# A change to a kernel

A Trainium2 kernel in Tile for eight cores. Each change is traced through the code before it is run; then its result is given, and at the end why.

## The inputs

From the reference program:

~~~python
kernel_name = 'mk_conv_seq_d1_conv_nchw512_b19259'
_drawn_inputs = setup_float32
def setup_float32(seed: int = 0):
    np.random.seed(seed)
    _w = jnp.asarray
    def _rec_inputs():
        import jax
        import jax.numpy as jnp
        _gk = jax.random.key(0)
        x = 7.22e-05 + 1 * jax.random.normal(jax.random.fold_in(_gk, 1), (16, 512, 32, 32), jnp.float32)
        return x
    x = _rec_inputs()
    def _L0_conv_setup():
        import jax, jax.numpy as jnp
        import numpy as np
        C = 512
        NUM_HEADS = 8
        HEAD_DIM = C // NUM_HEADS
        GROUPS = 32
        EPS = 1e-05
        def _group_norm(x, w, b):
            N, Cc, H, W = x.shape
            xg = x.reshape(N, GROUPS, Cc // GROUPS, H, W)
            mean = xg.mean(axis=(2, 3, 4), keepdims=True)
            var = xg.var(axis=(2, 3, 4), keepdims=True)
            xg = (xg - mean) * jax.lax.rsqrt(var + EPS)
            return xg.reshape(N, Cc, H, W) * w[None, :, None, None] + b[None, :, None, None]
        key = jax.random.key(0)
        ks = jax.random.split(key, 7)
        N, H, W = (16, 32, 32)
        x = jax.random.normal(ks[0], (N, C, H, W), dtype=jnp.float32)
        norm_w = jax.random.normal(ks[1], (C,), dtype=jnp.float32) * 0.02 + 1.0
        norm_b = jax.random.normal(ks[2], (C,), dtype=jnp.float32) * 0.02
        qkv_w = jax.random.normal(ks[3], (3 * C, C), dtype=jnp.float32) * (1.0 / np.sqrt(C))
        qkv_b = jax.random.normal(ks[4], (3 * C,), dtype=jnp.float32) * 0.02
        proj_w = jax.random.normal(ks[5], (C, C), dtype=jnp.float32) * (1.0 / np.sqrt(C))
        proj_b = jax.random.normal(ks[6], (C,), dtype=jnp.float32) * 0.02
        return {'x': x, 'norm_w': norm_w, 'norm_b': norm_b, 'qkv_w': qkv_w, 'qkv_b': qkv_b, 'proj_w': proj_w, 'proj_b': proj_b}
    _L0_conv_all = _L0_conv_setup()
    _L0_conv_in = {k: v for k, v in _L0_conv_all.items() if k in ('norm_w', 'norm_b', 'qkv_w', 'qkv_b', 'proj_w', 'proj_b', )}
    del _L0_conv_all
    return {
        "x": x,
        "L0_conv_norm_w": _L0_conv_in["norm_w"],
        "L0_conv_norm_b": _L0_conv_in["norm_b"],
        "L0_conv_qkv_w": _L0_conv_in["qkv_w"],
        "L0_conv_qkv_b": _L0_conv_in["qkv_b"],
        "L0_conv_proj_w": _L0_conv_in["proj_w"],
        "L0_conv_proj_b": _L0_conv_in["proj_b"],
    }
def setup_float32(seed=0):
    import zlib
    import numpy as np
    out = dict(_drawn_inputs(seed))
    spreads = {}
    factors = {'L0_conv_norm_w': 8.0,
     'L0_conv_qkv_b': 2.894,
     'L0_conv_proj_b': 21.776,
     'L0_conv_norm_b': 2.891}
    for name, (base, spread) in spreads.items():
        noise = np.random.default_rng([zlib.crc32(name.encode()), seed]).standard_normal(out[name].shape)
        drawn = base * np.exp(spread * noise) if base else spread * noise
        out[name] = jnp.asarray(drawn.astype(out[name].dtype))
    for name, factor in factors.items():
        out[name] = (out[name] * factor).astype(out[name].dtype)
    return out
def setup_inputs():
    return {k: jnp.asarray(v).astype(jnp.bfloat16) for k, v in setup_float32(0).items()}
~~~

## The kernel

This version passes the check below.

~~~python
import numpy as np
import concourse.bass as bass
from concourse import mybir
from concourse.libnrt import (
    PhysicalAddress,
    get_dma_mask_from_physical,
    logical_to_physical_core_id,
)
F16 = mybir.dt.float16
BF16 = mybir.dt.bfloat16
F32 = mybir.dt.float32
AF = mybir.ActivationFunctionType
ALU = mybir.AluOpType
AX = mybir.AxisListType
ENG = mybir.EngineType
NB = 2
C = 512
S = 1024
CHUNKS = {0: ((0, 512), (512, 512)), 1: ((0, 512), (512, 256), (768, 256))}
XCH = 256
NP = 4
NT = 8
LAG = 6
EPS = 1e-5
def input_shard_spec():
    return {"x": (("core_a", "core_b", "hbm"), None, None, None)}
def _constants():
    t = np.zeros((128, 128 + 128 + 4), np.float32)
    t[:, :128] = np.eye(128)
    for p in range(128):
        g = p // 16
        t[p, 128 + g * 16:128 + (g + 1) * 16] = 1.0 / 16.0
    for p in range(128):
        if p % 64 < 4:
            t[p, 256 + p % 64] = 1.0
    return t
class _Kernel:
    def __init__(self, tc, ins, outs):
        self.tc, self.nc = tc, tc.nc
        self.ins = ins
        self.out = outs[0][:, :, :, :].rearrange("n c h w -> n c (h w)")
    def setup(self, stack):
        tc, nc, ins = self.tc, self.nc, self.ins
        pool = stack.enter_context(tc.sbuf_pool(name="main", bufs=1))
        self.pool = pool
        self.ps_s = stack.enter_context(tc.psum_pool(name="ps_s", bufs=2))
        self.ps_r = stack.enter_context(tc.psum_pool(name="ps_r", bufs=4))
        self.raw = stack.enter_context(tc.sbuf_pool(name="raw", bufs=1))
        x = ins["x"][:, :, :, :].rearrange("n (t p) h w -> n p t (h w)", p=128)
        self.xb = [pool.tile([128, 4, S], BF16, name=f"xb{b}") for b in range(NB)]
        self.h = [pool.tile([128, 4, S], F16, name=f"h{b}") for b in range(NB)]
        self.wqkv = pool.tile([128, 4, 3 * C], F16, name="wqkv")
        self.wproj = pool.tile([128, 4, C], F16, name="wproj")
        self.q = [[pool.tile([128, S], F16, name=f"q{b}{p}") for p in range(NP)] for b in range(NB)]
        self.k = [[pool.tile([128, S], F16, name=f"k{b}{p}") for p in range(NP)] for b in range(NB)]
        self.v = [pool.tile([128, NT, 8, 65], F16, name=f"v{b}") for b in range(NB)]
        self.recv = [pool.tile([128, 7, 4 * XCH], BF16, name=f"recv{i}") for i in range(2)]
        self.nx = 0
        tab = pool.tile([128, 260], BF16, name="tab")
        nc.scalar.dma_start(out=tab[:], in_=nc.inline_tensor(_constants().astype(mybir.dt.np(BF16)), name="tab_const")[:, :])
        for t in range(4):
            nc.sync.dma_start(out=self.xb[0][:, t, :], in_=x[0, :, t, :])
        rows = pool.tile([24, 128], BF16, name="rows")
        for i, (nm, n) in enumerate((("L0_conv_norm_w", 4), ("L0_conv_norm_b", 4), ("L0_conv_proj_b", 4), ("L0_conv_qkv_b", 12))):
            nc.gpsimd.dma_start(out=rows[4 * i:4 * i + n, :], in_=ins[nm][:].rearrange("(t p) -> t p", p=128))
        wr = self.wr = self.raw.tile([128, 12, C], BF16, name="wr")
        wp = self.wp = self.raw.tile([128, 4, C], BF16, name="wp")
        wsrc = ins["L0_conv_qkv_w"][:, :].rearrange("(t p) c -> p t c", p=128)
        for sl in (slice(0, 8, 4), slice(8, 12), slice(1, 8, 4), slice(2, 8, 4), slice(3, 8, 4)):
            nc.sync.dma_start(out=wr[:, sl, :], in_=wsrc[:, sl, :])
        for t in range(0, 4, 2):
            nc.sync.dma_start(out=self.xb[1][:, t:t + 2, :], in_=x[1, :, t:t + 2, :])
        nc.sync.dma_start(out=wp[:], in_=ins["L0_conv_proj_w"][:, :].rearrange("(t p) c -> p t c", p=128))
        self.ident_b = tab[:, 0:128]
        self.ident_h = pool.tile([128, 128], F16, name="ident_h")
        self.gmat = pool.tile([128, 128], F32, name="gmat")
        self.ones = pool.tile([128, 128], BF16, name="ones")
        self.mask = pool.tile([128, 4], F32, name="mask")
        self.mt = [pool.tile([128, 128], BF16, name=f"mt{i}") for i in range(2)]
        self.nh = pool.tile([128, 4], F32, name="nh")
        warm = pool.tile([128, 1], F32, name="warm")
        self.scr = self.raw.tile([128, S], BF16, name="scr")
        self.vec = pool.tile([128, 24], F32, name="vec")
        self.qb8 = pool.tile([128, 4], F32, name="qb8")
        self.bv = pool.tile([128, 4], F16, name="bv")
        self.pbias = pool.tile([128, 4], F32, name="pbias")
        with tc.manual_schedule(engines={ENG.PE, ENG.DVE, ENG.Activation, ENG.Pool}):
            nc.gpsimd.memset(self.nh[:], -0.5)
            nc.scalar.activation(warm[:], self.nh[:, 0:1], AF.Exp)
            nc.gpsimd.memset(self.ones[:], 1.0)
            for i in range(2):
                nc.gpsimd.memset(self.mt[i][:], 0.0)
                nc.gpsimd.memset(self.v[i][:, :, :, 64:65], 1.0)
            nc.gpsimd.tensor_copy(self.gmat[:], tab[:, 128:256])
            nc.gpsimd.tensor_copy(self.mask[:], tab[:, 256:260])
            nc.gpsimd.tensor_copy(self.ident_h[:], tab[:, :128])
            self.begin_stats(0)
            self.act_stat(0, 1, 0), self.act_stat(0, 1, 1)
            self.bn(0, 0, 0), self.bn(0, 0, 1), self.bn_end(0, 0)
            self.bn(0, 2, 0), self.bn(0, 2, 1), self.bn_end(0, 2)
            vp = self.ps_r.tile([128, 24], BF16, name="vp", tag="r")
            nc.tensor.transpose(vp[:], rows[:], self.ident_b[:24, :24])
            nc.vector.tensor_copy(self.vec[:], vp[:])
            self.bn_neg(0, 1)
            self.bn(0, 3, 0), self.bn(0, 3, 1), self.bn_end(0, 3)
            self.wt(wr, 0, self.wqkv), self.wt(wr, 4, self.wqkv)
            self.group(0)
            self.group2(0)
            self.group3(0)
            for t, eng in ((0, nc.vector), (2, nc.scalar), (1, nc.vector), (3, nc.vector)):
                self.hnorm(0, t, eng)
            nc.vector.tensor_scalar(self.qb8[:], self.vec[:, 12:16], 0.125, None, op0=ALU.mult)
        self.ptp = stack.enter_context(tc.sbuf_pool(name="ptp", bufs=2))
        self.wk = stack.enter_context(tc.sbuf_pool(name="wk", bufs=2))
    def wt(self, src, o, dst):
        nc = self.nc
        pw = self.ps_r.tile([128, 4, 128], BF16, name="pw", tag="r")
        for t in range(4):
            nc.tensor.transpose(pw[:, t, :], src[:, o, t * 128:(t + 1) * 128], self.ident_b)
        nc.scalar.copy(dst[:, :, o * 128:(o + 1) * 128], pw[:])
    def f_pbias(self):
        nc = self.nc
        nc.vector.tensor_copy(self.bv[:], self.vec[:, 20:24])
        pb = self.ps_r.tile([128, 4], F32, name="pb", tag="r")
        for o in range(4):
            for t in range(4):
                nc.tensor.matmul(pb[:, o:o + 1], lhsT=self.wproj[:, t, o * 128:(o + 1) * 128], rhs=self.bv[:, t:t + 1], start=(t == 0), stop=(t == 3))
        nc.vector.tensor_tensor(self.pbias[:], pb[:], self.vec[:, 8:12], op=ALU.add)
    def begin_stats(self, b):
        pool = self.pool
        if b == 0:
            self.st, self.mv, self.gs, self.var, self.rs, self.sc, self.sh = ({} for _ in range(7))
        self.st[b] = pool.tile([128, 4, 2, 6], F32, name=f"st{b}")
        self.mv[b] = pool.tile([128, 4, 3], F32, name=f"mv{b}")
        self.gs[b] = pool.tile([128, 4, 3], F32, name=f"gs{b}")
        for nm, dst in (("var", self.var), ("rs", self.rs), ("sc", self.sc), ("sh", self.sh)):
            dst[b] = pool.tile([128, 4], F32, name=f"{nm}{b}")
    def bn(self, b, t, i):
        self.nc.vector.bn_stats(self.st[b][:, t, i, :], self.xb[b][:, t, i * 512:(i + 1) * 512])
    def act_stat(self, b, t, i):
        func, scale = ((AF.Identity, 1.0 / S), (AF.Square, 1.0 / 32.0))[i]
        self.nc.scalar.activation(self.scr[:], self.xb[b][:, t, :], func, scale=scale, accum_out=self.mv[b][:, t, i:i + 1])
    def bn_end(self, b, t):
        nc, mv = self.nc, self.mv[b]
        nc.vector.bn_aggr(mv[:, t, 0:2], self.st[b][:, t, :, :])
        nc.vector.scalar_tensor_tensor(mv[:, t, 1:2], mv[:, t, 0:1], mv[:, t, 0:1], mv[:, t, 1:2], op0=ALU.mult, op1=ALU.add)
        self.bn_neg(b, t)
    def bn_neg(self, b, t):
        mv = self.mv[b]
        self.nc.vector.tensor_scalar(mv[:, t, 2:3], mv[:, t, 0:1], -1.0, None, op0=ALU.mult)
    def group(self, b):
        gp = self.ps_r.tile([128, 12], F32, name="gp", tag="r")
        self.nc.tensor.matmul(gp[:], lhsT=self.gmat[:], rhs=self.mv[b][:].rearrange("p t k -> p (t k)"), start=True, stop=True)
        self.gp = gp
    def group2(self, b):
        nc, gs, var = self.nc, self.gs[b], self.var[b]
        nc.vector.tensor_copy(gs[:].rearrange("p t k -> p (t k)"), self.gp[:])
        for t in range(4):
            nc.vector.scalar_tensor_tensor(var[:, t:t + 1], gs[:, t, 0:1], gs[:, t, 2:3], gs[:, t, 1:2], op0=ALU.mult, op1=ALU.add)
        nc.vector.tensor_scalar(var[:], var[:], 0.0, EPS, op0=ALU.max, op1=ALU.add)
        nc.gpsimd.tensor_tensor(self.rs[b][:], var[:], self.nh[:], op=ALU.pow)
    def group3(self, b):
        nc, gs, sc, sh = self.nc, self.gs[b], self.sc[b], self.sh[b]
        nc.vector.tensor_tensor(sc[:], self.rs[b][:], self.vec[:, 0:4], op=ALU.mult)
        nc.vector.tensor_tensor(sh[:], gs[:, :, 0], sc[:], op=ALU.mult)
        nc.vector.tensor_tensor(sh[:], self.vec[:, 4:8], sh[:], op=ALU.subtract)
    def hnorm(self, b, t, eng):
        sc, sh = self.sc[b][:, t:t + 1], self.sh[b][:, t:t + 1]
        if eng is self.nc.scalar:
            eng.activation(self.h[b][:, t, :], self.xb[b][:, t, :], AF.Identity, scale=sc, bias=sh)
        else:
            eng.tensor_scalar(self.h[b][:, t, :], self.xb[b][:, t, :], sc, sh, op0=ALU.mult, op1=ALU.add)
    def f_qk(self, kind, b, p, half):
        nc = self.nc
        ps = self.ps_r.tile([128, 512], F32, name="ps_qk", tag="r")
        o = p if kind == "q" else 4 + p
        sl = slice(half * 512, half * 512 + 512)
        for t in range(4):
            nc.tensor.matmul(ps[:], lhsT=self.wqkv[:, t, o * 128:(o + 1) * 128], rhs=self.h[b][:, t, sl], start=(t == 0), stop=(t == 3))
        if kind == "q":
            nc.scalar.activation(self.q[b][p][:, sl], ps[:], AF.Identity, bias=self.qb8[:, p:p + 1], scale=0.125)
        else:
            nc.scalar.copy(self.k[b][p][:, sl], ps[:])
    def f_v(self, b, tt):
        nc = self.nc
        ps = self.ps_r.tile([128, 512], F32, name="ps_v", tag="r")
        for t in range(4):
            nc.tensor.matmul(ps[:], lhsT=self.h[b][:, t, tt * 128:(tt + 1) * 128], rhs=self.wqkv[:, t, 1024:1536], start=(t == 0), stop=(t == 3))
        nc.scalar.copy(self.v[b][:, tt, :, 0:64], ps[:].rearrange("p (h d) -> p h d", d=64))
    def f_mt(self, j):
        nc = self.nc
        nt = self.jobs[j][3]
        ps = self.ps_r.tile([128, 128], F32, name="ps_mt", tag="r")
        nc.tensor.matmul(ps[:], lhsT=self.mt[j % 2][:], rhs=self.ident_b, start=True, stop=True)
        ms = self.wk.tile([128, 128], BF16, name="ms")
        nc.scalar.copy(ms[:], ps[:])
        r = self.wk.tile([128, 4, 128], BF16, name="rrow", bufs=3)
        for i in range(nt):
            nc.vector.tensor_scalar(r[:, i, :], ms[:], self.mask[:, i:i + 1], None, op0=ALU.mult)
        self.r[j] = r
    def f_pv(self, j, hd):
        nc = self.nc
        b, c, p, nt, _ = self.jobs[j]
        pt = self.pt[j][hd]
        ps = self.ps_r.tile([128, 4, 65], F32, name="ps_pv", tag="r")
        for i in range(nt):
            for t in range(NT):
                nc.tensor.matmul(ps[:, i, :], lhsT=pt[:, t, i * 128:(i + 1) * 128], rhs=self.v[b][:, t, 2 * p + hd, :], start=(t == 0), stop=(t == NT - 1))
        rc = self.wk.tile([128, 4], F32, name=f"rc{hd}")
        nc.vector.reciprocal(rc[:, :nt], ps[:, :nt, 64])
        if hd == 0:
            self.on[j] = self.wk.tile([128, 4, 128], F16, name="on")
        nc.vector.tensor_tensor(self.on[j][:, :nt, hd * 64:hd * 64 + 64], ps[:, :nt, 0:64], rc[:, :nt].unsqueeze(2).to_broadcast([128, nt, 64]), op=ALU.mult)
    def f_ot(self, j):
        nc = self.nc
        b, c, p, nt, _ = self.jobs[j]
        w = nt * 128
        if p == 0:
            self.ot[b, c] = self.wk.tile([128, 4, 512], F16, name="ot")
        ps = self.ps_r.tile([128, 512], F16, name="ps_ot", tag="r")
        for i in range(nt):
            nc.tensor.transpose(ps[:, i * 128:(i + 1) * 128], self.on[j][:, i, :], self.ident_h[:])
        nc.scalar.copy(self.ot[b, c][:, p, :w], ps[:, :w])
    def f_proj(self, b, c, o):
        nc = self.nc
        c0, w = CHUNKS[b][c]
        if o == 0:
            self.y[b, c] = [self.wk.tile([128, 4, XCH], BF16, name="y", bufs=3) for _ in range(w // XCH)]
        ps = self.ps_r.tile([128, 512], F32, name="ps_y", tag="r")
        for p in range(4):
            nc.tensor.matmul(ps[:, :w], lhsT=self.wproj[:, p, o * 128:(o + 1) * 128], rhs=self.ot[b, c][:, p, :w], start=(p == 0), stop=(p == 3))
        for e, y in enumerate(self.y[b, c]):
            sl = slice(e * XCH, (e + 1) * XCH)
            nc.vector.scalar_tensor_tensor(y[:, o, :], ps[:, sl], self.pbias[:, o:o + 1], self.xb[b][:, o, c0 + e * XCH:c0 + (e + 1) * XCH], op0=ALU.add, op1=ALU.add)
        if o == 3:
            for e, y in enumerate(self.y[b, c]):
                self.exchange(b, c0 + e * XCH, y)
    def f_last_a(self, b, c, p):
        nc = self.nc
        c0, w = CHUNKS[b][c]
        if p == 0:
            self.acc = [self.ps_s.tile([128, S], F32, name="ps_s", tag="s") for _ in range(2)]
        for o in range(4):
            nc.tensor.matmul(self.acc[o // 2][:, (o % 2) * 512:(o % 2) * 512 + w], lhsT=self.wproj[:, p, o * 128:(o + 1) * 128], rhs=self.ot[b, c][:, p, :w], start=(p == 0), stop=(p == 3))
    def f_last_b(self, b, c):
        nc = self.nc
        c0, w = CHUNKS[b][c]
        y = self.wk.tile([128, 4, XCH], BF16, name="y", bufs=3)
        for o in range(4):
            nc.vector.scalar_tensor_tensor(y[:, o, :], self.acc[o // 2][:, (o % 2) * 512:(o % 2) * 512 + w], self.pbias[:, o:o + 1], self.xb[b][:, o, c0:c0 + w], op0=ALU.add, op1=ALU.add)
        self.exchange(b, c0, y)
    def exchange(self, b, s0, y):
        tc, nc = self.tc, self.nc
        recv = self.recv[self.nx % 2]
        self.nx += 1
        view = lambda n: self.out[n, :, s0:s0 + XCH].rearrange("(t p) s -> p t s", p=128)
        with tc.collective(replica_groups=[list(range(8))], shared_outs=[recv[:]], sems=7, alternate_barrier_sems=True) as cc:
            for arm in tc.SwitchCoreId([ENG.Pool, ENG.SP], n=128):
                rank = arm.logical % 8
                base = arm.logical - rank
                phys = lambda r: logical_to_physical_core_id(base + r, 0)
                mask = lambda r: get_dma_mask_from_physical(phys(r), phys(0))
                if rank == 0:
                    cc.wait_entry_barrier(synchronizes=[recv[:]])
                    nc.sync.dma_start(out=view(b), in_=y[:])
                    for r in range(1, 8):
                        cc.wait_inc(cc.sems[r - 1], bin(mask(r)).count("1"), acquire=[recv[:, r - 1, :]])
                        nc.sync.dma_start(out=view(2 * r + b), in_=recv[:, r - 1, :].rearrange("p (t s) -> p t s", t=4))
                else:
                    dst = PhysicalAddress.from_phys(phys(0), node_id=0)
                    cc.remote_dma(
                        recv[:, rank - 1, :],
                        y[:].rearrange("p t s -> p (t s)"),
                        remote_sem=cc.sems[rank - 1],
                        pid=dst.pnc,
                        routing_id=dst.rid,
                        dma_engine_mask=mask(rank),
                    )
    def step(self, n):
        nc = self.nc
        nsteps = len(self.steps)
        s_units, t_units = ([], []), ([], [])
        after = []
        if n < nsteps:
            j, i = self.steps[n]
            b, c, p, nt, s0 = self.jobs[j]
            q, k = self.q[b][p], self.k[b][p]
            for hd in range(2):
                r = slice(hd * 64, hd * 64 + 64)
                ps = self.ps_s.tile([128, S], F32, name="ps_s", tag="s")
                for half in range(2):
                    s_units[hd].append(lambda ps=ps, r=r, half=half: nc.tensor.matmul(
                        ps[:, half * 512:half * 512 + 512],
                        lhsT=q[r, s0 + i * 128:s0 + i * 128 + 128],
                        rhs=k[r, half * 512:half * 512 + 512], start=True, stop=True))
                after.append(lambda ps=ps, hd=hd: nc.vector.tensor_reduce(
                    self.mt[j % 2][:, hd * 64 + i:hd * 64 + i + 1], ps[:], axis=AX.X, op=ALU.max, negate=True))
        m = n - LAG
        exps = []
        if 0 <= m < nsteps:
            jt, it = self.steps[m]
            bt, ct, p_t, nt_t, st = self.jobs[jt]
            w = nt_t * 128
            per = 512 // w
            if it == 0:
                self.pt[jt] = [self.ptp.tile([128, NT, w], BF16, name=f"pt{hd}") for hd in range(2)]
            qt, kt = self.q[bt][p_t], self.k[bt][p_t]
            rr = self.r[jt]
            for u, hd in ((0, 1), (0, 0), (1, 1), (1, 0)):
                t0 = (2 * it + u) * per
                r = slice(hd * 64, hd * 64 + 64)
                ps = self.ps_r.tile([128, per, w], F32, name="ps_t", tag="r")
                for e in range(per):
                    t = t0 + e
                    t_units[hd].append(lambda ps=ps, r=r, t=t, e=e: nc.tensor.matmul(
                        ps[:, e, :], lhsT=kt[r, t * 128:(t + 1) * 128], rhs=qt[r, st:st + w], start=True, stop=False))
                    t_units[hd].append(lambda ps=ps, r=r, e=e, nt_t=nt_t: nc.tensor.matmul(
                        ps[:, e, :], lhsT=self.ones[r, :], rhs=rr[r, :nt_t, :].rearrange("p a b -> p (a b)"), start=False, stop=True))
                exps.append(lambda ps=ps, t0=t0, hd=hd: nc.scalar.activation(self.pt[jt][hd][:, t0:t0 + per, :], ps[:], AF.Exp))
        lane0 = s_units[0] + t_units[0]
        lane1 = t_units[1] + s_units[1]
        for a in range(max(len(lane0), len(lane1))):
            for lane in (lane0, lane1):
                if a < len(lane):
                    lane[a]()
        for f in after:
            f()
        for f in exps:
            f()
    def run(self):
        tc, nc = self.tc, self.nc
        self.jobs = [(b, c, p, CHUNKS[b][c][1] // 128, CHUNKS[b][c][0]) for b in range(NB) for c in range(len(CHUNKS[b])) for p in range(NP)]
        self.steps = [(j, i) for j, job in enumerate(self.jobs) for i in range(job[3])]
        first = {}
        for n, (j, i) in enumerate(self.steps):
            first.setdefault(j, n)
        nj = len(self.jobs)
        self.r, self.pt, self.on, self.ot, self.y = {}, {}, {}, {}, {}
        tasks = []
        QK, PV, OT, MT = 1060, 265, 66, 60
        add = lambda lo, hi, ns, f: tasks.append((lo, hi, len(tasks), ns, f))
        wr, wp = self.wr, self.wp
        X = 21
        for o in (8, 9, 10, 11):
            add(0, 1, 264, lambda o=o: self.wt(wr, o, self.wqkv))
        for p in range(1, 4):
            for o in (p, 4 + p):
                add(0, 4 * p - 3, 264, lambda o=o: self.wt(wr, o, self.wqkv))
        for o in range(4):
            add(7 + o, 7 + o, 264, lambda o=o: self.wt(wp, o, self.wproj))
        add(12, 12, 100, self.f_pbias)
        for j, (b, c, p, nt, s0) in enumerate(self.jobs):
            need = first[j] - (2 if j else 1)
            lo = -1 if b == 0 else X
            if c == 0:
                for kind, half in (("q", 0), ("k", 0), ("k", 1)):
                    add(lo, need, QK, lambda kind=kind, b=b, p=p, half=half: self.f_qk(kind, b, p, half))
            elif c == 1:
                add(lo, need, QK, lambda b=b, p=p: self.f_qk("q", b, p, 1))
            if c == 0 and p == 0:
                for t in range(NT):
                    add(lo if b else 0, first[j] + 4 + LAG - 1 - (NT - t) // 2, QK, lambda b=b, t=t: self.f_v(b, t))
            e = first[j] + nt
            add(e, e, MT, lambda j=j: self.f_mt(j))
            e += LAG
            add(e, e, PV * nt, lambda j=j: self.f_pv(j, 0))
            e += nt // 4
            add(e, e, PV * nt, lambda j=j: self.f_pv(j, 1))
            add(e + 1, e + 1, OT * nt, lambda j=j: self.f_ot(j))
            if j >= nj - NP:
                add(e + 1, e + 2, 132 * 4, lambda b=b, c=c, p=p: self.f_last_a(b, c, p))
                if p == NP - 1:
                    add(e + 1, e + 2, 0, lambda b=b, c=c: self.f_last_b(b, c))
            elif p == NP - 1:
                for o in range(4):
                    add(e + 2 + o, e + 4 + o, 264 * nt, lambda b=b, c=c, o=o: self.f_proj(b, c, o))
        self.begin_stats(1)
        for t in range(2):
            add(8 + 3 * t, 8 + 3 * t, 0, lambda t=t: self.bn(1, t, 0))
            add(10 + 3 * t, 10 + 3 * t, 0, lambda t=t: (self.bn(1, t, 1), self.bn_end(1, t)))
            for i in range(2):
                add(8 + 3 * t + 2 * i, 8 + 3 * t + 2 * i, 0, lambda t=t, i=i: self.act_stat(1, 2 + t, i))
        add(15, 15, 0, lambda: [self.bn_neg(1, t) for t in (2, 3)])
        add(16, 16, 0, lambda: self.group(1))
        add(17, 17, 0, lambda: self.group2(1))
        add(18, 18, 0, lambda: self.group3(1))
        for t in range(4):
            add(18, 18, 0, lambda t=t: self.hnorm(1, t, nc.gpsimd))
        last = max(t[1] for t in tasks)
        pending = sorted(tasks, key=lambda t: (t[1], t[2]))
        with tc.manual_schedule(engines={ENG.PE, ENG.DVE, ENG.Activation, ENG.Pool}):
            for n in range(-1, last + 1):
                if n >= 0:
                    self.step(n)
                spent, rest = 0, []
                budget = 1900 if n < LAG else 1600
                for t in pending:
                    lo, hi, _, ns, f = t
                    if lo <= n and (hi <= n or (spent + ns <= budget and n >= 0)):
                        f()
                        spent += ns
                    else:
                        rest.append(t)
                pending = rest
        assert not pending
def kernel(tc, ins, outs):
    from contextlib import ExitStack
    with ExitStack() as stack:
        kern = _Kernel(tc, ins, outs)
        kern.setup(stack)
        kern.run()
~~~

## The check

Each version is built for the chip and then run in the instruction-level simulator with its race detector on. The run must end, and the outputs must be finite and agree with the reference within bounds. A version can fail by a data race, a semaphore race, a deadlock, NaN or inf, wrong values, a read of memory that it has not written, or a refusal by the build. The simulator fills memory that was never written with NaN and refuses most reads of bytes that still belong to an earlier tile. Tile gives a tile its slot at its first write; tiles of one tag take their slots in the order in which the code first writes them, while other ready work may be reordered; a deadlock over slots is found when the kernel is built. The race detector takes semaphore waits and drains, with what follows from them, as order. Queue order serves between TensorE's matmuls and transposes, except in the row-tile case below; on another engine it does not order a compute instruction's write after an earlier compute instruction's read, whatever the distance. It also counts as data races, when nothing orders them, two engines on one PSUM bank and 32-partition quadrant, reads included; two matmuls from different row tiles of one tiling mode into one bank and quadrant; and two Pool instructions in which different Q7 cores both read or both write the same 16 partitions, the cores being counted from each operand's start partition. A wait on an engine's compute instruction covers its earlier compute instructions. Most reads of SBUF or PSUM bytes last written under another tensor's name are refused, padding included.

## Change 1, to the kernel above

~~~diff
--- before.py
+++ after.py
@@ -18,9 +18,9 @@
 S = 1024
 CHUNKS = {0: ((0, 512), (512, 512)), 1: ((0, 512), (512, 256), (768, 256))}
 XCH = 256
-NP = 4
+NQ = 2
 NT = 8
-LAG = 6
+LAG = 10
 EPS = 1e-5
 def input_shard_spec():
     return {"x": (("core_a", "core_b", "hbm"), None, None, None)}
@@ -31,8 +31,8 @@
         g = p // 16
         t[p, 128 + g * 16:128 + (g + 1) * 16] = 1.0 / 16.0
     for p in range(128):
-        if p % 64 < 4:
-            t[p, 256 + p % 64] = 1.0
+        if p % 32 < 4:
+            t[p, 256 + p % 32] = 1.0
     return t
 class _Kernel:
     def __init__(self, tc, ins, outs):
@@ -43,44 +43,52 @@
         tc, nc, ins = self.tc, self.nc, self.ins
         pool = stack.enter_context(tc.sbuf_pool(name="main", bufs=1))
         self.pool = pool
-        self.ps_s = stack.enter_context(tc.psum_pool(name="ps_s", bufs=2))
+        self.ps_s = stack.enter_context(tc.psum_pool(name="ps_s", bufs=4))
         self.ps_r = stack.enter_context(tc.psum_pool(name="ps_r", bufs=4))
-        self.raw = stack.enter_context(tc.sbuf_pool(name="raw", bufs=1))
+        self.ptp = stack.enter_context(tc.sbuf_pool(name="ptp", bufs=2))
+        self.wk = stack.enter_context(tc.sbuf_pool(name="wk", bufs=2))
         x = ins["x"][:, :, :, :].rearrange("n (t p) h w -> n p t (h w)", p=128)
         self.xb = [pool.tile([128, 4, S], BF16, name=f"xb{b}") for b in range(NB)]
-        self.h = [pool.tile([128, 4, S], F16, name=f"h{b}") for b in range(NB)]
+        h = pool.tile([128, 4, S], F16, name="h")
+        self.h = [h, h]
         self.wqkv = pool.tile([128, 4, 3 * C], F16, name="wqkv")
         self.wproj = pool.tile([128, 4, C], F16, name="wproj")
-        self.q = [[pool.tile([128, S], F16, name=f"q{b}{p}") for p in range(NP)] for b in range(NB)]
-        self.k = [[pool.tile([128, S], F16, name=f"k{b}{p}") for p in range(NP)] for b in range(NB)]
+        self.q = [[pool.tile([128, S], F16, name=f"q{b}{p}") for p in range(4)] for b in range(NB)]
+        self.k = [[pool.tile([128, S], F16, name=f"k{b}{p}") for p in range(4)] for b in range(NB)]
         self.v = [pool.tile([128, NT, 8, 65], F16, name=f"v{b}") for b in range(NB)]
-        self.recv = [pool.tile([128, 7, 4 * XCH], BF16, name=f"recv{i}") for i in range(2)]
-        self.nx = 0
+        self.recv = pool.tile([128, 7, 4 * XCH], BF16, name="recv")
         tab = pool.tile([128, 260], BF16, name="tab")
         nc.scalar.dma_start(out=tab[:], in_=nc.inline_tensor(_constants().astype(mybir.dt.np(BF16)), name="tab_const")[:, :])
         for t in range(4):
             nc.sync.dma_start(out=self.xb[0][:, t, :], in_=x[0, :, t, :])
-        rows = pool.tile([24, 128], BF16, name="rows")
-        for i, (nm, n) in enumerate((("L0_conv_norm_w", 4), ("L0_conv_norm_b", 4), ("L0_conv_proj_b", 4), ("L0_conv_qkv_b", 12))):
-            nc.gpsimd.dma_start(out=rows[4 * i:4 * i + n, :], in_=ins[nm][:].rearrange("(t p) -> t p", p=128))
-        wr = self.wr = self.raw.tile([128, 12, C], BF16, name="wr")
-        wp = self.wp = self.raw.tile([128, 4, C], BF16, name="wp")
+        rows = pool.tile([20, 128], BF16, name="rows")
+        for i, (nm, s0) in enumerate((("L0_conv_norm_w", 0), ("L0_conv_norm_b", 0), ("L0_conv_proj_b", 0), (None, 0), ("L0_conv_qkv_b", 2 * C))):
+            if nm:
+                nc.gpsimd.dma_start(out=rows[4 * i:4 * i + 4, :], in_=ins[nm][s0:s0 + C].rearrange("(t p) -> t p", p=128))
+        qb = ins["L0_conv_qkv_b"][0:C].rearrange("(q g a d) -> q a g d", q=2, g=4, a=2)
+        for Q in range(NQ):
+            nc.gpsimd.dma_start(out=rows[12 + 2 * Q:14 + 2 * Q, :].rearrange("a (g d) -> a g d", g=4), in_=qb[Q])
+        wr = self.wr = self.ptp.tile([128, NT, 512], BF16, name="wr", tag="pt2")
+        wv = self.wv = self.ptp.tile([128, NT, 512], BF16, name="wv", tag="pt3")
         wsrc = ins["L0_conv_qkv_w"][:, :].rearrange("(t p) c -> p t c", p=128)
-        for sl in (slice(0, 8, 4), slice(8, 12), slice(1, 8, 4), slice(2, 8, 4), slice(3, 8, 4)):
-            nc.sync.dma_start(out=wr[:, sl, :], in_=wsrc[:, sl, :])
+        for a in (0, 4):
+            nc.sync.dma_start(out=wr[:, a:a + 2, :], in_=wsrc[:, a:a + 2, :])
+        nc.sync.dma_start(out=wv[:, 0:4, :], in_=wsrc[:, 8:12, :])
+        for a in (2, 6):
+            nc.sync.dma_start(out=wr[:, a:a + 2, :], in_=wsrc[:, a:a + 2, :])
         for t in range(0, 4, 2):
             nc.sync.dma_start(out=self.xb[1][:, t:t + 2, :], in_=x[1, :, t:t + 2, :])
-        nc.sync.dma_start(out=wp[:], in_=ins["L0_conv_proj_w"][:, :].rearrange("(t p) c -> p t c", p=128))
+        nc.sync.dma_start(out=wv[:, 4:8, :], in_=ins["L0_conv_proj_w"][:, :].rearrange("(t p) c -> p t c", p=128))
         self.ident_b = tab[:, 0:128]
         self.ident_h = pool.tile([128, 128], F16, name="ident_h")
         self.gmat = pool.tile([128, 128], F32, name="gmat")
         self.ones = pool.tile([128, 128], BF16, name="ones")
         self.mask = pool.tile([128, 4], F32, name="mask")
-        self.mt = [pool.tile([128, 128], BF16, name=f"mt{i}") for i in range(2)]
+        self.mt = [pool.tile([128, 2, 4, 4], BF16, name=f"mt{i}") for i in range(2)]
         self.nh = pool.tile([128, 4], F32, name="nh")
         warm = pool.tile([128, 1], F32, name="warm")
-        self.scr = self.raw.tile([128, S], BF16, name="scr")
-        self.vec = pool.tile([128, 24], F32, name="vec")
+        self.scr = pool.tile([128, S], BF16, name="scr")
+        self.vec = pool.tile([128, 20], F32, name="vec")
         self.qb8 = pool.tile([128, 4], F32, name="qb8")
         self.bv = pool.tile([128, 4], F16, name="bv")
         self.pbias = pool.tile([128, 4], F32, name="pbias")
@@ -98,29 +106,37 @@
             self.act_stat(0, 1, 0), self.act_stat(0, 1, 1)
             self.bn(0, 0, 0), self.bn(0, 0, 1), self.bn_end(0, 0)
             self.bn(0, 2, 0), self.bn(0, 2, 1), self.bn_end(0, 2)
-            vp = self.ps_r.tile([128, 24], BF16, name="vp", tag="r")
-            nc.tensor.transpose(vp[:], rows[:], self.ident_b[:24, :24])
+            vp = self.ps_r.tile([128, 20], BF16, name="vp", tag="r")
+            nc.tensor.transpose(vp[:], rows[:], self.ident_b[:20, :20])
             nc.vector.tensor_copy(self.vec[:], vp[:])
             self.bn_neg(0, 1)
             self.bn(0, 3, 0), self.bn(0, 3, 1), self.bn_end(0, 3)
-            self.wt(wr, 0, self.wqkv), self.wt(wr, 4, self.wqkv)
+            for o in (0, 1, 4, 5):
+                self.wt_qk(o)
             self.group(0)
             self.group2(0)
             self.group3(0)
-            for t, eng in ((0, nc.vector), (2, nc.scalar), (1, nc.vector), (3, nc.vector)):
+            for t, eng in ((2, nc.gpsimd), (0, nc.vector), (1, nc.vector), (3, nc.vector)):
                 self.hnorm(0, t, eng)
             nc.vector.tensor_scalar(self.qb8[:], self.vec[:, 12:16], 0.125, None, op0=ALU.mult)
-        self.ptp = stack.enter_context(tc.sbuf_pool(name="ptp", bufs=2))
-        self.wk = stack.enter_context(tc.sbuf_pool(name="wk", bufs=2))
-    def wt(self, src, o, dst):
+    def wt(self, o, src, dst):
         nc = self.nc
         pw = self.ps_r.tile([128, 4, 128], BF16, name="pw", tag="r")
         for t in range(4):
-            nc.tensor.transpose(pw[:, t, :], src[:, o, t * 128:(t + 1) * 128], self.ident_b)
+            nc.tensor.transpose(pw[:, t, :], src[:, t * 128:(t + 1) * 128], self.ident_b)
         nc.scalar.copy(dst[:, :, o * 128:(o + 1) * 128], pw[:])
+    def wt_qk(self, o):
+        nc = self.nc
+        pw = self.ps_r.tile([128, 4, 2, 2, 32], BF16, name="pw", tag="r")
+        for t in range(4):
+            nc.tensor.transpose(pw[:, t].rearrange("p h a d -> p (h a d)"), self.wr[:, o, t * 128:(t + 1) * 128], self.ident_b)
+        c0 = (o // 2) * 256 + (o % 2) * 64
+        for a in range(2):
+            dst = self.wqkv[:, :, c0 + a * 128:c0 + a * 128 + 64].rearrange("p t (h d) -> p t h d", d=32)
+            nc.scalar.copy(dst, pw[:, :, :, a, :])
     def f_pbias(self):
         nc = self.nc
-        nc.vector.tensor_copy(self.bv[:], self.vec[:, 20:24])
+        nc.vector.tensor_copy(self.bv[:], self.vec[:, 16:20])
         pb = self.ps_r.tile([128, 4], F32, name="pb", tag="r")
         for o in range(4):
             for t in range(4):
@@ -151,10 +167,9 @@
     def group(self, b):
         gp = self.ps_r.tile([128, 12], F32, name="gp", tag="r")
         self.nc.tensor.matmul(gp[:], lhsT=self.gmat[:], rhs=self.mv[b][:].rearrange("p t k -> p (t k)"), start=True, stop=True)
-        self.gp = gp
+        self.nc.vector.tensor_copy(self.gs[b][:].rearrange("p t k -> p (t k)"), gp[:])
     def group2(self, b):
         nc, gs, var = self.nc, self.gs[b], self.var[b]
-        nc.vector.tensor_copy(gs[:].rearrange("p t k -> p (t k)"), self.gp[:])
         for t in range(4):
             nc.vector.scalar_tensor_tensor(var[:, t:t + 1], gs[:, t, 0:1], gs[:, t, 2:3], gs[:, t, 1:2], op0=ALU.mult, op1=ALU.add)
         nc.vector.tensor_scalar(var[:], var[:], 0.0, EPS, op0=ALU.max, op1=ALU.add)
@@ -191,36 +206,37 @@
         nc = self.nc
         nt = self.jobs[j][3]
         ps = self.ps_r.tile([128, 128], F32, name="ps_mt", tag="r")
-        nc.tensor.matmul(ps[:], lhsT=self.mt[j % 2][:], rhs=self.ident_b, start=True, stop=True)
+        nc.tensor.matmul(ps[:], lhsT=self.mtw[j][:], rhs=self.ident_b, start=True, stop=True)
         ms = self.wk.tile([128, 128], BF16, name="ms")
         nc.scalar.copy(ms[:], ps[:])
         r = self.wk.tile([128, 4, 128], BF16, name="rrow", bufs=3)
         for i in range(nt):
             nc.vector.tensor_scalar(r[:, i, :], ms[:], self.mask[:, i:i + 1], None, op0=ALU.mult)
         self.r[j] = r
-    def f_pv(self, j, hd):
-        nc = self.nc
-        b, c, p, nt, _ = self.jobs[j]
-        pt = self.pt[j][hd]
+    def f_pv(self, j, g):
+        nc = self.nc
+        b, c, Q, nt, _ = self.jobs[j]
+        pt = self.pt[j][g]
         ps = self.ps_r.tile([128, 4, 65], F32, name="ps_pv", tag="r")
         for i in range(nt):
             for t in range(NT):
-                nc.tensor.matmul(ps[:, i, :], lhsT=pt[:, t, i * 128:(i + 1) * 128], rhs=self.v[b][:, t, 2 * p + hd, :], start=(t == 0), stop=(t == NT - 1))
-        rc = self.wk.tile([128, 4], F32, name=f"rc{hd}")
+                nc.tensor.matmul(ps[:, i, :], lhsT=pt[:, t, i * 128:(i + 1) * 128], rhs=self.v[b][:, t, 4 * Q + g, :], start=(t == 0), stop=(t == NT - 1))
+        rc = self.wk.tile([128, 4], F32, name=f"rc{g % 2}")
         nc.vector.reciprocal(rc[:, :nt], ps[:, :nt, 64])
-        if hd == 0:
-            self.on[j] = self.wk.tile([128, 4, 128], F16, name="on")
-        nc.vector.tensor_tensor(self.on[j][:, :nt, hd * 64:hd * 64 + 64], ps[:, :nt, 0:64], rc[:, :nt].unsqueeze(2).to_broadcast([128, nt, 64]), op=ALU.mult)
-    def f_ot(self, j):
-        nc = self.nc
-        b, c, p, nt, _ = self.jobs[j]
+        e = g // 2
+        if g % 2 == 0:
+            self.on[j, e] = self.wk.tile([128, 4, 128], F16, name="on")
+        nc.vector.tensor_tensor(self.on[j, e][:, :nt, (g % 2) * 64:(g % 2) * 64 + 64], ps[:, :nt, 0:64], rc[:, :nt].unsqueeze(2).to_broadcast([128, nt, 64]), op=ALU.mult)
+    def f_ot(self, j, e):
+        nc = self.nc
+        b, c, Q, nt, _ = self.jobs[j]
         w = nt * 128
-        if p == 0:
+        if Q == 0 and e == 0:
             self.ot[b, c] = self.wk.tile([128, 4, 512], F16, name="ot")
         ps = self.ps_r.tile([128, 512], F16, name="ps_ot", tag="r")
         for i in range(nt):
-            nc.tensor.transpose(ps[:, i * 128:(i + 1) * 128], self.on[j][:, i, :], self.ident_h[:])
-        nc.scalar.copy(self.ot[b, c][:, p, :w], ps[:, :w])
+            nc.tensor.transpose(ps[:, i * 128:(i + 1) * 128], self.on[j, e][:, i, :], self.ident_h[:])
+        nc.scalar.copy(self.ot[b, c][:, 2 * Q + e, :w], ps[:, :w])
     def f_proj(self, b, c, o):
         nc = self.nc
         c0, w = CHUNKS[b][c]
@@ -239,20 +255,19 @@
         nc = self.nc
         c0, w = CHUNKS[b][c]
         if p == 0:
-            self.acc = [self.ps_s.tile([128, S], F32, name="ps_s", tag="s") for _ in range(2)]
+            self.acc = [self.ps_s.tile([128, 512], F32, name="ps_s", tag="s") for _ in range(4)]
         for o in range(4):
-            nc.tensor.matmul(self.acc[o // 2][:, (o % 2) * 512:(o % 2) * 512 + w], lhsT=self.wproj[:, p, o * 128:(o + 1) * 128], rhs=self.ot[b, c][:, p, :w], start=(p == 0), stop=(p == 3))
+            nc.tensor.matmul(self.acc[o][:, :w], lhsT=self.wproj[:, p, o * 128:(o + 1) * 128], rhs=self.ot[b, c][:, p, :w], start=(p == 0), stop=(p == 3))
     def f_last_b(self, b, c):
         nc = self.nc
         c0, w = CHUNKS[b][c]
         y = self.wk.tile([128, 4, XCH], BF16, name="y", bufs=3)
         for o in range(4):
-            nc.vector.scalar_tensor_tensor(y[:, o, :], self.acc[o // 2][:, (o % 2) * 512:(o % 2) * 512 + w], self.pbias[:, o:o + 1], self.xb[b][:, o, c0:c0 + w], op0=ALU.add, op1=ALU.add)
+            nc.vector.scalar_tensor_tensor(y[:, o, :], self.acc[o][:, :w], self.pbias[:, o:o + 1], self.xb[b][:, o, c0:c0 + w], op0=ALU.add, op1=ALU.add)
         self.exchange(b, c0, y)
     def exchange(self, b, s0, y):
         tc, nc = self.tc, self.nc
-        recv = self.recv[self.nx % 2]
-        self.nx += 1
+        recv = self.recv
         view = lambda n: self.out[n, :, s0:s0 + XCH].rearrange("(t p) s -> p t s", p=128)
         with tc.collective(replica_groups=[list(range(8))], shared_outs=[recv[:]], sems=7, alternate_barrier_sems=True) as cc:
             for arm in tc.SwitchCoreId([ENG.Pool, ENG.SP], n=128):
@@ -279,101 +294,108 @@
     def step(self, n):
         nc = self.nc
         nsteps = len(self.steps)
-        s_units, t_units = ([], []), ([], [])
-        after = []
+        grp = [slice(32 * g, 32 * g + 32) for g in range(4)]
+        lanes = [[], [], [], []]
+        s_units, t_units = [[] for _ in range(4)], [[] for _ in range(4)]
+        after, exps = [], []
         if n < nsteps:
-            j, i = self.steps[n]
-            b, c, p, nt, s0 = self.jobs[j]
-            q, k = self.q[b][p], self.k[b][p]
-            for hd in range(2):
-                r = slice(hd * 64, hd * 64 + 64)
-                ps = self.ps_s.tile([128, S], F32, name="ps_s", tag="s")
-                for half in range(2):
-                    s_units[hd].append(lambda ps=ps, r=r, half=half: nc.tensor.matmul(
-                        ps[:, half * 512:half * 512 + 512],
-                        lhsT=q[r, s0 + i * 128:s0 + i * 128 + 128],
-                        rhs=k[r, half * 512:half * 512 + 512], start=True, stop=True))
-                after.append(lambda ps=ps, hd=hd: nc.vector.tensor_reduce(
-                    self.mt[j % 2][:, hd * 64 + i:hd * 64 + i + 1], ps[:], axis=AX.X, op=ALU.max, negate=True))
+            j, half, i = self.steps[n]
+            b, c, Q, nt, s0 = self.jobs[j]
+            q, k = self.q[b][2 * Q:2 * Q + 2], self.k[b][2 * Q:2 * Q + 2]
+            for g in range(4):
+                ps = self.ps_s.tile([128, 512], F32, name="ps_s", tag="s")
+                for a in range(2):
+                    s_units[g].append(lambda ps=ps, r=grp[g], a=a: nc.tensor.matmul(
+                        ps[:], lhsT=q[a][r, s0 + i * 128:s0 + i * 128 + 128],
+                        rhs=k[a][r, half * 512:half * 512 + 512], start=(a == 0), stop=(a == 1)))
+                after.append(lambda ps=ps, g=g: nc.vector.tensor_reduce(
+                    self.mt[j % 2][:, half, g, i:i + 1], ps[:], axis=AX.X, op=ALU.max, negate=True))
         m = n - LAG
-        exps = []
         if 0 <= m < nsteps:
-            jt, it = self.steps[m]
-            bt, ct, p_t, nt_t, st = self.jobs[jt]
+            jt = self.steps[m][0]
+            it = m - self.first[jt]
+            bt, ct, Qt, nt_t, st = self.jobs[jt]
             w = nt_t * 128
             per = 512 // w
             if it == 0:
-                self.pt[jt] = [self.ptp.tile([128, NT, w], BF16, name=f"pt{hd}") for hd in range(2)]
-            qt, kt = self.q[bt][p_t], self.k[bt][p_t]
+                self.pt[jt] = [self.ptp.tile([128, NT, w], BF16, name=f"pt{g}") for g in range(4)]
+            qt, kt = self.q[bt][2 * Qt:2 * Qt + 2], self.k[bt][2 * Qt:2 * Qt + 2]
             rr = self.r[jt]
-            for u, hd in ((0, 1), (0, 0), (1, 1), (1, 0)):
-                t0 = (2 * it + u) * per
-                r = slice(hd * 64, hd * 64 + 64)
+            t0 = it * per
+            for g in (2, 3, 0, 1):
                 ps = self.ps_r.tile([128, per, w], F32, name="ps_t", tag="r")
                 for e in range(per):
-                    t = t0 + e
-                    t_units[hd].append(lambda ps=ps, r=r, t=t, e=e: nc.tensor.matmul(
-                        ps[:, e, :], lhsT=kt[r, t * 128:(t + 1) * 128], rhs=qt[r, st:st + w], start=True, stop=False))
-                    t_units[hd].append(lambda ps=ps, r=r, e=e, nt_t=nt_t: nc.tensor.matmul(
-                        ps[:, e, :], lhsT=self.ones[r, :], rhs=rr[r, :nt_t, :].rearrange("p a b -> p (a b)"), start=False, stop=True))
-                exps.append(lambda ps=ps, t0=t0, hd=hd: nc.scalar.activation(self.pt[jt][hd][:, t0:t0 + per, :], ps[:], AF.Exp))
-        lane0 = s_units[0] + t_units[0]
-        lane1 = t_units[1] + s_units[1]
-        for a in range(max(len(lane0), len(lane1))):
-            for lane in (lane0, lane1):
+                    t_units[g].append(lambda ps=ps, r=grp[g], e=e: nc.tensor.matmul(
+                        ps[:, e, :], lhsT=self.ones[r, :], rhs=rr[r, :nt_t, :].rearrange("p a b -> p (a b)"), start=True, stop=False))
+                    for a in range(2):
+                        t_units[g].append(lambda ps=ps, r=grp[g], e=e, a=a: nc.tensor.matmul(
+                            ps[:, e, :], lhsT=kt[a][r, (t0 + e) * 128:(t0 + e + 1) * 128], rhs=qt[a][r, st:st + w],
+                            start=False, stop=(a == 1)))
+                exps.append(lambda ps=ps, g=g: nc.scalar.activation(self.pt[jt][g][:, t0:t0 + per, :], ps[:], AF.Exp))
+        lanes = [s_units[0] + t_units[0], s_units[1] + t_units[1], t_units[2] + s_units[2], t_units[3] + s_units[3]]
+        for a in range(max(len(lane) for lane in lanes)):
+            for lane in lanes:
                 if a < len(lane):
                     lane[a]()
         for f in after:
             f()
+        if after and (half, i) == (1, nt - 1):
+            self.mtw[j] = self.wk.tile([128, 128], BF16, name="mtw")
+            wide = lambda x: self.mt[j % 2][:, x].unsqueeze(2).to_broadcast([128, 4, 8, 4])
+            nc.vector.tensor_tensor(self.mtw[j][:].rearrange("p (g a i) -> p g a i", g=4, i=4), wide(0), wide(1), op=ALU.min)
         for f in exps:
             f()
     def run(self):
         tc, nc = self.tc, self.nc
-        self.jobs = [(b, c, p, CHUNKS[b][c][1] // 128, CHUNKS[b][c][0]) for b in range(NB) for c in range(len(CHUNKS[b])) for p in range(NP)]
-        self.steps = [(j, i) for j, job in enumerate(self.jobs) for i in range(job[3])]
-        first = {}
-        for n, (j, i) in enumerate(self.steps):
+        self.jobs = [(b, c, Q, CHUNKS[b][c][1] // 128, CHUNKS[b][c][0]) for b in range(NB) for c in range(len(CHUNKS[b])) for Q in range(NQ)]
+        self.steps = [(j, half, i) for j, job in enumerate(self.jobs) for half in range(2) for i in range(job[3])]
+        first = self.first = {}
+        for n, (j, _, _) in enumerate(self.steps):
             first.setdefault(j, n)
         nj = len(self.jobs)
-        self.r, self.pt, self.on, self.ot, self.y = {}, {}, {}, {}, {}
+        self.r, self.pt, self.on, self.ot, self.y, self.mtw = ({} for _ in range(6))
         tasks = []
         QK, PV, OT, MT = 1060, 265, 66, 60
         add = lambda lo, hi, ns, f: tasks.append((lo, hi, len(tasks), ns, f))
-        wr, wp = self.wr, self.wp
-        X = 21
-        for o in (8, 9, 10, 11):
-            add(0, 1, 264, lambda o=o: self.wt(wr, o, self.wqkv))
-        for p in range(1, 4):
-            for o in (p, 4 + p):
-                add(0, 4 * p - 3, 264, lambda o=o: self.wt(wr, o, self.wqkv))
+        wr, wv = self.wr, self.wv
+        X = 19
+        for o in (2, 3, 6, 7):
+            add(0, 2, 264, lambda o=o: self.wt_qk(o))
         for o in range(4):
-            add(7 + o, 7 + o, 264, lambda o=o: self.wt(wp, o, self.wproj))
-        add(12, 12, 100, self.f_pbias)
-        for j, (b, c, p, nt, s0) in enumerate(self.jobs):
+            add(0, 6, 264, lambda o=o: self.wt(8 + o, wv[:, o, :], self.wqkv))
+        for o in range(4):
+            add(8 + o, 8 + o, 264, lambda o=o: self.wt(o, wv[:, 4 + o, :], self.wproj))
+        add(13, 13, 100, self.f_pbias)
+        for j, (b, c, Q, nt, s0) in enumerate(self.jobs):
             need = first[j] - (2 if j else 1)
             lo = -1 if b == 0 else X
             if c == 0:
-                for kind, half in (("q", 0), ("k", 0), ("k", 1)):
-                    add(lo, need, QK, lambda kind=kind, b=b, p=p, half=half: self.f_qk(kind, b, p, half))
+                for kind, half, dl in (("q", 0, 0), ("k", 0, 0), ("k", 1, 4)):
+                    for a in range(2):
+                        add(lo, need + dl, QK, lambda kind=kind, b=b, p=2 * Q + a, half=half: self.f_qk(kind, b, p, half))
             elif c == 1:
-                add(lo, need, QK, lambda b=b, p=p: self.f_qk("q", b, p, 1))
-            if c == 0 and p == 0:
+                for a in range(2):
+                    add(lo, need, QK, lambda b=b, p=2 * Q + a: self.f_qk("q", b, p, 1))
+            if c == 0 and Q == 0:
                 for t in range(NT):
-                    add(lo if b else 0, first[j] + 4 + LAG - 1 - (NT - t) // 2, QK, lambda b=b, t=t: self.f_v(b, t))
-            e = first[j] + nt
+                    add(lo if b else 1, first[j] + (13 if b == 0 else LAG + 8 - 1 - (NT - t) // 2), QK, lambda b=b, t=t: self.f_v(b, t))
+            ns = 2 * nt
+            e = first[j] + ns
             add(e, e, MT, lambda j=j: self.f_mt(j))
             e += LAG
-            add(e, e, PV * nt, lambda j=j: self.f_pv(j, 0))
-            e += nt // 4
-            add(e, e, PV * nt, lambda j=j: self.f_pv(j, 1))
-            add(e + 1, e + 1, OT * nt, lambda j=j: self.f_ot(j))
-            if j >= nj - NP:
-                add(e + 1, e + 2, 132 * 4, lambda b=b, c=c, p=p: self.f_last_a(b, c, p))
-                if p == NP - 1:
-                    add(e + 1, e + 2, 0, lambda b=b, c=c: self.f_last_b(b, c))
-            elif p == NP - 1:
+            for g in range(4):
+                at = e + g * min(nt, self.jobs[j + 1][3]) // 2 if j < nj - 1 else e
+                add(at, at, PV * nt, lambda j=j, g=g: self.f_pv(j, g))
+                if g % 2 == 1:
+                    at += 1
+                    add(at, at, OT * nt, lambda j=j, e=g // 2: self.f_ot(j, e))
+                    if j >= nj - NQ:
+                        add(at + (j < nj - 1), at + (j < nj - 1), 132 * 4, lambda b=b, c=c, p=2 * Q + g // 2: self.f_last_a(b, c, p))
+            if j == nj - 1:
+                add(at, at, 0, lambda b=b, c=c: self.f_last_b(b, c))
+            elif Q == NQ - 1:
                 for o in range(4):
-                    add(e + 2 + o, e + 4 + o, 264 * nt, lambda b=b, c=c, o=o: self.f_proj(b, c, o))
+                    add(at + 1 + o, at + 2 + o, 264 * nt, lambda b=b, c=c, o=o: self.f_proj(b, c, o))
         self.begin_stats(1)
         for t in range(2):
             add(8 + 3 * t, 8 + 3 * t, 0, lambda t=t: self.bn(1, t, 0))
@@ -393,7 +415,7 @@
                 if n >= 0:
                     self.step(n)
                 spent, rest = 0, []
-                budget = 1900 if n < LAG else 1600
+                budget = 1900 if n < LAG + 2 else 1500
                 for t in pending:
                     lo, hi, _, ns, f = t
                     if lo <= n and (hi <= n or (spent + ns <= budget and n >= 0)):
~~~

### Trace

1. The diff in order.
   - Constants: `NP`→`NQ = 2`, `LAG = 10`, mask period 32.
   - Pools: `ps_s` gets 4 bufs. `ptp` and `wk` open early, and `raw` goes.
   - Tiles: one `h` serves both batches, and one `recv` serves all exchanges. `rows` and `vec` have 20 entries. `wr`/`wv` sit in `ptp` under tags `pt2`/`pt3`. `mt` becomes [128,2,4,4].
   - `wt_qk` permutes the q/k columns. `group` copies `gp` out at once. One `hnorm` moves to Pool.
   - `f_mt` reads the new `mtw`. `f_pv`/`f_ot` use four heads g. `acc` is four one-bank tiles.
   - `step` uses four 32-row lanes, and `run` has new task times.

2. Column permutation. `c0 = (o // 2) * 256 + (o % 2) * 64`, with `c0 + a * 128`. For o=0, heads 0 and 1 go to columns 0..63 (a=0) and 128..191 (a=1). For o=1, heads 2 and 3 go to 64..127 and 192..255. For o=4, c0=512. So block 2Q+a holds half a of heads 4Q..4Q+3, 32 rows each. The q bias view `"(q g a d) -> q a g d"` fills row 12+2Q+a with (g d), the same order. `vec[:, 16:20]` is `qkv_b[1024:1536]`, the v bias. All 20 rows are written: 0..11, 12..15 and 16..19. The layout agrees.

3. Scores. Each g writes its own bank, with a=0 as start and a=1 as stop, both on rows 32g. The Trainium skill, TensorE page, allows row tiles starting at 0/32/64/96. Different row tiles of one tiling mode in one bank and quadrant would collide if nothing orders them. Here each `ps_s` and `ps_t` tile is written from one row group only. When a slot is reused, the new writer waits for the DVE or ACT reader of the old tile, which itself waited for the old matmuls. PSUM is 4+4 banks, exactly eight.

4. First writes and slots. `lanes` gives a=0: s0, s1, t2, t3; a=2: t0, t1; a=3 (per=1): s2, s3. Thus `ps_s` goes 0,1,2,3 and `ps_r` goes 2,3,0,1. Could four live r tiles lock with a task's tile? Each task tile has its reader emitted in the task, and `gp` no longer survives into a step. All four exps are emitted before the next task. No cycle is seen.

5. Accumulation for w=256, per=2. Three matmuls finish e=0 before e=1 starts, so the second start clears bits only of a completed group. The PSUM page's hazard of two open groups in one bank does not arise.

6. Maxima. `mtw` is min over both halves of the negated maxima, column g*32+a*4+i. Input [128,4,1,4] broadcast to [128,4,8,4] matches the output view, three free dims, both inputs in SBUF from partition 0. After the identity matmul, row 32g+i holds head g, tile i. The mask keeps p%32==i, and `ones[r, :]` sums 32 rows. For nt=2, i=2,3 are old or zero but finite, since `mt` is memset, and the mask drops them. `half`, `i` and `j` are not rebound later in `step`.

7. Does the shared `h` lose batch 0 before its last read? `hnorm(1)` is emitted at 18. Job 3's q half 1 has need = 24-2 = 22, so the budget must be run.
   - n=-1: q0, k0 for p=0,1. n=0: four `wt_qk` plus three v transposes (1848). n=1: k1 p0 plus the last v transpose. n=2: k1 p1.
   - n=3..6: q p2, q p3, k0 p2, k0 p3. n=7: k1 p2. n=8: 264+60+1060, k1 p3.
   - n=9, 10, 11: f_v 0, 1, 2, each with one wproj transpose. n=12: f_v 3. n=13: f_v 4..7 forced.
   - n=14: job 2 q p0, p1 forced. n=15: job 3 q p2 (1060 ≤ 1500). n=16: `f_mt(1)` 60 + q p3 = 1120 ≤ 1500.
   
   All batch 0 reads are issued by 16. Batch 1 reads have lo=19, after the write at 18. The write waits for the PE reads by Tile's tracking. Closed, by two steps.

8. `first` = 0, 8, 16, 24, 32, 40, 48, 52, 56, 60; 64 steps. Job 0's k half 1 is done at 2, used at 4. Job 1's is done by 8, used at 12. `f_v` for batch 1 ends by 49, and pv starts at 50.

9. `pt` slots. `wr` takes one of two pt2 slots, job 0 the other (step 10), and job 1 takes `wr`'s at 18; `wr` was last read at 0, `wv` at 11. Job 2 at 26 needs job 0's pv, done at 24. Job 5 at 50 needs job 3's, done at 48. Job 7 at 62 needs job 5's, done at 61. Job 8 at 66 needs job 6's, done at 65; job 9 at 70 needs 69. Closed.

10. `rrow`, 3 bufs: at 60 jobs 6, 7, 8 live and job 5 ended at 57; at 64 jobs 7, 8, 9 live and job 6 ended at 61. `on`, 2 bufs: job 9 allocates both at 74, but `f_ot(8,1)` has hi 74 and a lower index, so it comes first. `ot`: chunk (1,2) at 72 reuses (1,0), whose projections end by 67. `acc` first written at 73, after the last score at 63. `f_last_a` runs p=0 at 73, then p=1, 2, 3 at 75 in index order, each after its `f_ot`; `f_last_b` follows.

11. Space per partition: xb 16, h 8, wqkv 12, wproj 4, q and k 32, v 16.25, recv 14, scr 2, small about 3: about 107 KiB. ptp is 4 tags × 2 × 8 = 64, wk about 20. About 191 KiB against about 208.

12. One `recv`. Could a peer's next write land while rank 0 still drains it? Each collective names `shared_outs=[recv[:]]`, and rank 0 calls `cc.wait_entry_barrier(synchronizes=[recv[:]])` before reading. Even formerly the third exchange reused the first's buffer under the same entry barrier. Now the reuse distance is one, with barrier semaphores alternating. The tile's earlier DMA reads are what `shared_outs=[recv[:]]` synchronizes. The barrier's internals are not printed; the printed lines show an ordering request on the right bytes.

13. Pool `hnorm(0,2)` uses SBUF operands only, as legal as the batch 1 ones. Its start partition is 0, so cores keep their own partitions.

14. Weighing: no fault was found. The riskiest access is the overwrite of `h` at step 18, closed by q p3 being issued at 16. Next is back-to-back use of `recv`, closed by the entry barrier naming it. Forecast: it passes, with some doubt over the collective and the builder's view of row group 96.

Verdict before the run: it passes the check (chance of passing: 77 in 100).

### Result

The version passed the check.

## Why change 1 passed

A near version deadlocked:

~~~text
concourse.bass_interp.DeadlockException: Deadlock detected!
Tile pt2_5304 (needed by I-5346, InstActivation from kernel.py::334) is waiting for a slot of tag 'pt2' (without tag= or offset=, a tile's tag is its name) of pool 'ptp' (bufs=2); all of that tag's slots are held by pt2_3767, pt2_5020.
Tile ps_pv_5350 (needed by I-5351, InstMatmult from kernel.py::223) is waiting for a slot of tag 'r' of pool 'ps_r' (bufs=4); all of that tag's slots are held by ps_t_5306, ps_t_5307, ps_t_5308, ps_t_5309.
If the tiles on a line above must be live at the same time, raise bufs= for their tag or give some of them another tag.
[cut]
~~~

From that version to this one:

~~~diff
--- before.py
+++ after.py
@@ -385,5 +385,5 @@
             e += LAG
             for g in range(4):
-                at = e + g * nt // 2 if j < nj - 1 else e
+                at = e + g * min(nt, self.jobs[j + 1][3]) // 2 if j < nj - 1 else e
                 add(at, at, PV * nt, lambda j=j, g=g: self.f_pv(j, g))
                 if g % 2 == 1:
~~~

The easiest break is the boundary where a job with nt = 4 is followed by one with nt = 2: job 5 (first step 40), followed by jobs 6 (48) and 7 (52). Job 6's exps begin at 58, job 7's at 62, and each job takes one of two slots per `pt` tag.

Job 5's pv tasks start at e = 40 + 8 + 10 = 58. With `at = e + g * nt // 2` they fall at 58, 60, 62, 64. `step(62)` runs before the tasks of 62, so job 7's exp into `pt2` would need a slot while job 5's g = 2 read is still due at 62. Its slots would be held by jobs 5 and 6, and the four `ps_t` tiles, waiting for their exps, would fill tag `r`. The `ps_pv` that would free job 5's tile then gets no PSUM slot. The message shows this shape: an InstActivation waiting for `pt2`, and `ps_pv` waiting behind four `ps_t`. The message names no job, but the changed line alters the task times of job 5 alone, the only job whose successor has a smaller `nt`.

With `min(nt, self.jobs[j + 1][3])` the tasks fall at 58, 59, 60, 61, all before `step(62)`.

On a chip. No chip run of this version is shown, and a pass in the simulator leaves that open.

The trace in hindsight. The forecast was right. Step 9 decided it: job 7 at 62 needs job 5's pv, done at 61, the very slot the near version lost. Step 4 says "No cycle is seen" before the pt slots were counted; step 9 supplies that count. Step 9's "Job 5 at 50 needs job 3's, done at 48" recounts correctly: job 3's e is 24 + 8 + 10 = 42, its tasks at 42, 44, 46, 48. Step 10's "`f_last_a` runs p=0 at 73, then p=1, 2, 3 at 75" recounts correctly too: job 8's e is 56 + 4 + 10 = 70, its pv at 70, 71, 72, 73, so p=0 is at 73 and p=1 at 75, and job 9's p=2 and p=3 at 75; the sequence stands. Step 12 rested on unprinted barrier internals; the simulator pass settles that doubt for the checker only.

To carry over. When tasks that free a rotating tile are spaced by their own job's length, check them against the next jobs' lengths: where a long job is followed by short ones under `manual_schedule`, and the last read needs a PSUM slot while tiles waiting for the step's exps hold them all, that read must be issued before the step that first writes the tile two jobs later with two slots.
